# A change to a kernel

A Trainium2 kernel in raw Bass. Each change is traced through the code before it is run; then its result is given, and at the end why.

## The inputs

From the reference program:

~~~python
kernel_name = 'mk_decoder_postln_d4_seqx_r8_01f4f5'
~~~

The reference program's inputs, by name, type and shape:

~~~text
x: float32 [16, 128, 128]
ctx_1024: float32 [16, 128, 128]
mask_BxS2_bk1: bool [16, 128]
mask_BxS2_bk0: bool [16, 128]
L0_attn_Wq: float32 [128, 1024]
L0_attn_bq: float32 [1024]
L0_attn_Wkv: float32 [128, 256]
L0_attn_bkv: float32 [256]
L0_attn_Wo: float32 [1024, 128]
L0_xattn_Wq: float32 [128, 128]
L0_xattn_bq: float32 [128]
L0_xattn_Wk: float32 [128, 128]
L0_xattn_bk: float32 [128]
L0_xattn_Wv: float32 [128, 128]
L0_xattn_bv: float32 [128]
L0_xattn_Wo: float32 [128, 128]
L0_xattn_bo: float32 [128]
L0_ffn_router_w: float32 [8, 128]
L0_ffn_gate_w: float32 [8, 128, 256]
L0_ffn_gate_b: float32 [8, 256]
L0_ffn_up_w: float32 [8, 128, 256]
L0_ffn_up_b: float32 [8, 256]
L0_ffn_down_w: float32 [8, 256, 128]
L0_ffn_down_b: float32 [8, 128]
L1_attn_qkv_w: float32 [128, 384]
L1_attn_qkv_b: float32 [384]
L1_attn_proj_w: float32 [128, 128]
L1_attn_proj_b: float32 [128]
L1_attn_rel_bias: float32 [127, 16]
L1_xattn_Wq: float32 [128, 128]
L1_xattn_bq: float32 [128]
L1_xattn_Wk: float32 [128, 128]
L1_xattn_bk: float32 [128]
L1_xattn_Wv: float32 [128, 128]
L1_xattn_bv: float32 [128]
L1_xattn_Wo: float32 [128, 128]
L1_xattn_bo: float32 [128]
L1_ffn_We: float32 [8, 128, 128]
L1_ffn_be: float32 [8, 128]
L1_ffn_Wg: float32 [128, 8]
L1_ffn_bg: float32 [8]
L2_attn_W_Q: float32 [128, 128]
L2_attn_W_K: float32 [128, 128]
L2_attn_W_V: float32 [128, 128]
L2_attn_W_O: float32 [128, 128]
L2_xattn_Wq: float32 [128, 1024]
L2_xattn_Wkv: float32 [128, 2048]
L2_xattn_Wo: float32 [1024, 128]
L2_xattn_bo: float32 [128]
L2_ffn_w_gate: float32 [384, 128]
L2_ffn_w_up: float32 [384, 128]
L2_ffn_w_down: float32 [128, 384]
L3_attn_Wq: float32 [128, 128]
L3_attn_Wk: float32 [128, 128]
L3_attn_Wv: float32 [128, 128]
L3_attn_Wo: float32 [128, 128]
L3_xattn_g1: float32 [128]
L3_xattn_b1: float32 [128]
L3_xattn_g2: float32 [128]
L3_xattn_b2: float32 [128]
L3_xattn_Wq: float32 [128, 1024]
L3_xattn_Wkv: float32 [128, 2048]
L3_xattn_Wout: float32 [1024, 128]
L3_ffn_ln_gamma: float32 [128]
L3_ffn_ln_beta: float32 [128]
L3_ffn_fc1_q: int32 [128, 512]
L3_ffn_fc1_scales: float32 [1, 512]
L3_ffn_fc1_bias: float32 [512]
L3_ffn_fc2_q: int32 [512, 128]
L3_ffn_fc2_scales: float32 [4, 128]
L3_ffn_fc2_bias: float32 [128]
~~~

## The kernel

This version passes the check below. Parts that the changes do not touch are left out, as marked.

~~~python
from contextlib import ExitStack
import numpy as np
import concourse.bass as bass
from concourse import mybir
F32 = mybir.dt.float32
BF16 = mybir.dt.bfloat16
I32 = mybir.dt.int32
U8 = mybir.dt.uint8
ALU = mybir.AluOpType
ACT = mybir.ActivationFunctionType
AX = mybir.AxisListType
B, S, D = 16, 128, 128
G = 4
NIT = B // G
P = 128
EPS = 1e-5
NEG = -1e30
# ... lines 18 to 32 stand in the diff
UNITS = {"mqa": 2, "h8": 4, "h8r": 4, "moe": 8, "lin": 2, "h64c": 4, "h64m": 8, "ffn": 2}
SOFTMAX = ("mqa", "h8", "h8r", "h64m", "h64c")
STAGES = {
    "scores": tuple(UNITS),
    "negmax": ("mqa", "h8", "h8r", "h64m"),
    "clip": ("h64c",),
# ... lines 39 to 43 left out
    "pt_act": ("h64m",),
    "pt_dve": ("mqa", "h8", "h8r", "h64c"),
    "acc": ("moe", "lin", "ffn"),
# ... lines 47 to 51 left out
LOOP_A = [
    Layer("L0_attn", "mqa", mask="causal"),
    Layer("L0_xattn", "h8", mask="causal", ctx=True, bias=True, out_bias=True),
    Layer("L0_ffn", "moe"),
    Layer("L1_attn", "h8", mask="relpos", bias=True, out_bias=True),
    Layer("L1_xattn", "h8", ctx=True, bias=True, out_bias=True),
    Layer("L1_ffn", "lin"),
    Layer("L2_attn", "h8r", mask="causal"),
    Layer("L2_xattn", "h64c", ctx=True, out_bias=True),
# ... lines 61 to 63 left out
LOOP_C = [
    Layer("L3_attn", "h8r", mask="causal"),
    Layer("L3_xattn", "h64m", mask="keys"),
    Layer("L3_ffn", "ffn"),
]
class Plan:
    def __init__(self, layers, order=None):
        self.layers = layers
        self.steps = order or [(L, b) for L in range(len(layers)) for b in range(G)]
        self.before = {s: self.steps.index((L - 1, b)) for s, (L, b) in enumerate(self.steps) if L}
        self.units, self.first, self.last = [], [], []
        for s, (L, b) in enumerate(self.steps):
            self.first.append(len(self.units))
# ... lines 77 to 90 stand in the diff
                self.after.setdefault(2 * self.last[s] + half, []).append((what, s))
        self.uses = []
        for n in self.slots():
            for half in (0, 1):
                for what, s in self.after.get(2 * n + half, []):
                    if what == "output" and self.kind(s) in SOFTMAX:
                        self.uses.append((s, "y", "dve"))
                    if what == "turn":
                        self.uses.append((s, "xT", "act"))
            self.uses += self.early.get(n, [])
        normalised = [(half, s) for half in self.after for what, s in self.after[half] if what == "normalise"]
        assert sorted(normalised) == sorted(normalised, key=lambda x: x[1])
        self.at = {(s, name): u for u, (s, name, _) in enumerate(self.uses)}
    def rest(self, s):
        return 3 if self.kind(s) in SOFTMAX and not self.tight(s) else 2
    def tight(self, s):
        return self.kind(s) in ("mqa", "lin") or self.next_kind(s) in ("lin", "ffn")
# ... lines 108 to 118 left out
    def affine_next(self, s):
        return self.next_kind(s) in ("h64m", "ffn")
    def rest(self, s):
        tight = self.kind(s) in ("mqa", "lin") or self.next_kind(s) in ("lin", "ffn")
        if tight or self.kind(s) not in SOFTMAX:
            parts = [("output", 4), ("normalise", 6)]
        else:
            parts = [("output", 7), ("normalise", 9)]
        at = parts[-1][1]
        if self.affine_next(s):
            at += 2
            parts.append(("normalise_again", at))
        if self.next_kind(s):
# ... lines 132 to 138 stand in the diff
    def count(self, stage, n):
        return sum(self.kind(s) in STAGES[stage] for s, _ in self.units[:n + 1])
    def used_by(self, eng, u):
        return sum(e == eng for _, _, e in self.uses[:u + 1])
def heads_view(ap, n):
    return ap.rearrange("p (n k) -> p n k", n=n)
def over(ap, n):
    return ap.unsqueeze(1).to_broadcast([ap.shape[0], n, ap.shape[1]])
def along(ap, n):
    return ap.unsqueeze(2).to_broadcast([ap.shape[0], ap.shape[1], n])
def quantised_ffn(nc, sb, sem, scope, w, w_in, dram, cols, state, state_t, ident, neg_half, banks, q_in, fc1_q, fc2_q):
    NT, FC = B * S, 3
    QMAX = 32767.0
    wq = sb("wq", [P, 9, D], scope=scope)
    wr = sb("wr", [P, 9, D], scope=scope)
    wt = sb("wt", [P, 9, D], scope=scope)
# ... lines 155 to 157 left out
    xq = sb("xq", [P, B, D], scope=scope)
# ... lines 159 to 168 left out
    R = sb("b_r", [P, B, D], scope=scope)
# ... lines 170 to 179 left out
    with nc.Block() as block:
        @block.sync
        def _(sp):
# ... lines 183 to 188 left out
        def _(dve):
# ... lines 190 to 260 left out
            def stats(g):
# ... lines 262 to 264 left out
                dve.tensor_tensor(R[:, sl, :], heads_view(banks[u % 8][:, :], 4), state[:, sl, :], ALU.add).then_inc(down_taken, 1)
# ... lines 266 to 284 left out
        def _(pool):
# ... lines 286 to 299 left out
        def _(pe):
            pe.wait_ge(wq_ready, 1)
            for u in range(N_W):
                for j in range(3):
                    mm = pe.transpose(banks[u][:, j * P:(j + 1) * P], wr[:, 3 * u + j, :], ident)
                mm.then_inc(bank_full, 1)
            for t in range(N_X):
                pe.wait_ge(xq_ready, t + 1)
                for j in range(4):
                    mm = pe.transpose(banks[N_W + t][:, j * P:(j + 1) * P], xq[:, 4 * t + j, :], ident)
# ... lines 310 to 318 left out
            for g in range(4):
                u = N_W + N_X + N_H + g
                for j in range(4):
                    t = 4 * g + j
                    for c in range(FC):
                        mm = pe.matmul(banks[u % 8][:, j * D:(j + 1) * D], hid[:, c, t * S:(t + 1) * S], wt[:, 6 + c, :], start=c == 0, stop=c == FC - 1)
                mm.then_inc(bank_full, 1)
            for g in range(4):
                u = N_W + N_X + N_H + 4 + g
                pe.wait_ge(x_ready, g + 1)
                for j in range(4):
                    mm = pe.transpose(banks[u % 8][:, j * S:(j + 1) * S], state[:, 4 * g + j, :], ident)
                mm.then_inc(bank_full, 1)
        @block.scalar
        def _(act):
            for u in range(N_W):
                act.wait_ge(bank_full, u + 1)
                act.activation(wt[:, 3 * u:3 * u + 3, :], heads_view(banks[u][:, 0:3 * P], 3), ACT.Copy).then_inc(bank_taken, 1)
# ... lines 337 to 357 left out
            for g in range(4):
                u = N_W + N_X + N_H + 4 + g
                act.wait_ge(bank_full, u + 1)
                act.activation(state_t[:, 4 * g:4 * g + 4, :], heads_view(banks[u % 8][:, :], 4), ACT.Copy).then_inc(bank_taken, 1)
def decoder_kernel(nc, dram, out, cols):
    ctx = ExitStack()
    with ctx:
        def sb(name, shape, dt=F32, scope=ctx):
            return scope.enter_context(nc.sbuf_tensor(name, shape, dt))
        def sem(name):
            return ctx.enter_context(nc.semaphore(name))
# ... lines 369 to 389 left out
        score_bank = [ctx.enter_context(nc.psum_tensor(f"score_bank{i}", [P, 512], F32)) for i in range(3)]
# ... lines 391 to 393 left out
        const = sb("const", [P, sum(n for _, n in cols["const"].values())])
        ident = part(const, "const", "ident")
# ... lines 396 to 401 left out
        state = sb("state", [P, B, D])
        def run_loop(tag, plan, w, scope, last_loop, state_t=None):
            X = sb(tag + "x", [P, G, D], scope=scope)
            XT = sb(tag + "xt", [P, G, S], scope=scope)
            XR = sb(tag + "xr", [P, G, D], scope=scope)
            R = sb(tag + "r", [P, G, D], scope=scope)
            st6 = sb(tag + "st6", [P, G, 6], scope=scope)
# ... lines 409 to 415 stand in the diff
            rinv = sb(tag + "rinv", [P, 4, 4], scope=scope)
            OT = sb(tag + "ot", [P, 2, 8, S], scope=scope)
            QK = sb(tag + "qk", [P, 2, 2, S], scope=scope)
            RT2 = sb(tag + "rt", [P, 2, 2, S], scope=scope)
            Qg = sb(tag + "qg", [P, 2, 4, S], scope=scope)
            Km = sb(tag + "km", [P, 2, 4, S], scope=scope)
            Vm = sb(tag + "vm", [P, 2, 4, D], scope=scope)
            Qz = sb(tag + "qz", [P, 2, 8, 2, S], scope=scope)
# ... lines 424 to 430 stand in the diff
                CX = sb(tag + "cx", [P, G, D], scope=scope)
                LH = sb(tag + "lh", [P, G, D], scope=scope)
                st6b = sb(tag + "st6b", [P, G, 6], scope=scope)
                mv2 = sb(tag + "mv2", [P, G, 2], scope=scope)
# ... lines 435 to 438 left out
            else:
                CT = sb(tag + "ct", [P, G, S], scope=scope)
                Q8 = sb(tag + "q8", [P, 3, 8, S], scope=scope)
                K8 = sb(tag + "k8", [P, 3, S], scope=scope)
                V8 = sb(tag + "v8", [P, 3, D], scope=scope)
                mask_u8 = sb(tag + "mask_u8", [P, G, S], U8, scope=scope)
                clip_hi = sb(tag + "clip_hi", [P, G, S], scope=scope)
# ... lines 446 to 456 left out
            with nc.Block() as block:
                @block.vector
                def _(dve):
                    dve.memset(Km[:, :, :, :], 0.0)
                @block.gpsimd
                def _(pool):
# ... lines 463 to 466 left out
            names = [plan.layers[L].name for L, _ in plan.steps]
            def used(eng, s, name):
                u = plan.at[s, name]
# ... lines 470 to 473 left out
            def state_t_ready(eng, s):
                if s not in plan.before:
# ... lines 476 to 479 left out
                else:
                    after_reader(eng, plan.before[s], "xT")
            def state_ready(eng, s):
                if s not in plan.before:
# ... lines 484 to 487 left out
                else:
                    eng.wait_ge(sems["x_ready"], plan.before[s] + 1)
            def weights(eng, s):
                eng.wait_ge(w_in[names[s]], 16)
            def W(s, name):
                return part(w[names[s]], names[s], name)
            def routed(s):
                return sum(plan.kind(t) in ("moe", "lin") for t in range(s + 1))
            def second_of(n):
                s, i, kind, _ = plan.unit(n)
                return value_bank if kind in ("moe", "ffn") and i % 2 else second_bank
            def out_before(n):
                k = 0
                for m in range(min(n, plan.n)):
                    s, i, kind, _ = plan.unit(m)
                    k += kind in ("mqa", "h64c", "h64m") or (kind in ("h8", "h8r") and i == 3)
                return k
            with nc.Block() as block:
                @block.sync
                def _(sp):
# ... lines 508 to 520 left out
                def _(pe):
                    def open_use(s, name):
                        u = plan.at[s, name]
# ... lines 524 to 526 left out
                    def project(s, name):
# ... lines 528 to 531 left out
                        if name not in ("gateT", "biases") and kind != "h64m":
                            state_t_ready(pe, s)
                        kv = XT
                        if plan.layer(s).ctx and name != "q0" and name != "q1":
                            pe.wait_ge(sems["ctx_in"], 16)
                            kv = CT
                        xt = XT[:, b, :]
                        if kind == "mqa" and name != "kv":
                            for j in range(4):
                                h = 4 * int(name[1]) + j
                                mm = pe.matmul(bank[:, j * S:(j + 1) * S], W(s, "Wq")[:, h * P:(h + 1) * P], xt, start=True, stop=True)
# ... lines 543 to 545 left out
                        elif name == "qk":
                            pe.matmul(bank[:, 0:S], W(s, "Wq"), xt, start=True, stop=True)
                            mm = pe.matmul(bank[:, S:2 * S], W(s, "Wk"), kv[:, b, :], start=True, stop=True)
                            if kind == "h8r":
                                pe.matmul(bank[:, 2 * S:3 * S], W(s, "Wq_turned"), xt, start=True, stop=True)
                                mm = pe.matmul(bank[:, 3 * S:4 * S], W(s, "Wk_turned"), xt, start=True, stop=True)
                        elif name == "v":
                            mm = pe.matmul(bank[:, 0:D], kv[:, b, :], W(s, "Wv"), start=True, stop=True)
                        elif name == "router":
                            mm = pe.matmul(bank[:, 0:64], xt, W(s, "Wr"), start=True, stop=True)
                        elif name == "gateT":
                            pe.wait_ge(sems["route_ready"], routed(s))
                            mm = pe.transpose(bank[0:NE, 0:P], gatew[:, b, :], ident)
                        elif name == "biases":
                            after_reader(pe, s, "gateT")
                            mm = pe.matmul(bank[:, 0:D], gatewT[:, b, :], W(s, "be")[0:NE, :], start=True, stop=True)
                        elif kind == "h64c":
                            half = int(name[1])
                            for j in range(4):
                                c = 4 * half + j
                                to = bank[:, j * S:(j + 1) * S]
                                if name[0] == "q":
                                    mm = pe.matmul(to, W(s, "Wq")[:, c * P:(c + 1) * P], xt, start=True, stop=True)
                                if name[0] == "k":
                                    mm = pe.matmul(to, W(s, "Wk")[:, c * P:(c + 1) * P], CT[:, b, :], start=True, stop=True)
                            if name[0] == "v":
                                mm = pe.matmul(bank[:, :], CT[:, b, :], W(s, "Wv")[:, half * 512:(half + 1) * 512], start=True, stop=True)
                        else:
                            if name == "c":
                                pe.wait_ge(sems["ctx_norm"], 1)
                            else:
                                after_reader(pe, s, "c")
                                after_reader(pe, plan.before[s], "xT")
                                i = int(name[1])
                            if name == "c":
                                mm = pe.transpose(bank[:, 0:S], CX[:, b, :], ident)
                            elif name[0] == "q":
                                for j in range(4):
                                    c = 4 * i + j
                                    mm = pe.matmul(bank[:, j * S:(j + 1) * S], W(s, "Wq")[:, c * P:(c + 1) * P], KV[:, b, 1, :], start=True, stop=True)
                            elif name[0] == "k":
                                for j in range(2):
                                    c = 2 * i + j
                                    mm = pe.matmul(bank[:, j * 256:(j + 1) * 256], W(s, "Wk")[:, c * P:(c + 1) * P],
                                                   KV[:, b, :, :].rearrange("p a k -> p (a k)"), start=True, stop=True)
                            else:
                                mm = pe.matmul(bank[:, :], KV[:, b, i // 2, :], W(s, "Wv")[:, (i % 2) * 512:(i % 2 + 1) * 512], start=True, stop=True)
                        mm.then_inc(sems["proj_ready"], 1)
                    def scores(n):
                        s, i, kind, b = plan.unit(n)
                        bank = score_bank[n % 3]
                        if n >= 3:
                            k3 = plan.unit(n - 3)[2]
                            done = {"moe": ("gate_done", "gate"), "lin": ("acc_done", "acc"), "ffn": ("silu_done", "silu"),
                                    "h64c": ("clip_done", "clip")}.get(k3, ("exp_done", "exp"))
                            pe.wait_ge(sems[done[0]], plan.count(done[1], n - 3))
                        if i == 0:
                            if kind in SOFTMAX:
                                for name, _, _ in EARLY[kind]:
                                    if name[0] != "v":
                                        after_reader(pe, s, name)
                            if kind in ("moe", "lin"):
# ... lines 608 to 610 left out
                            if kind in ("h8", "h8r"):
                                pe.wait_ge(sems["masked"], (1 + sum(plan.kind(t) in ("h8", "h8r") for t in range(s))))
                            if kind == "h64m" and b == 0:
# ... lines 614 to 623 left out
                        elif mask == "relpos":
                            pe.matmul(bank[:, :], ident, W(s, "relpos")[:, i * 512:(i + 1) * 512], start=True, stop=False)
                        if kind == "mqa":
                            for j in range(4):
                                mm = pe.matmul(bank[:, j * S:(j + 1) * S], Q8[:, plan.ring(s, 3), 4 * i + j, :], K8[:, plan.ring(s, 3), :], start=False, stop=j == 3)
                        elif kind in ("h8", "h8r"):
                            mm = pe.matmul(bank[:, :], Qg[:, plan.ring(s, 2), i, :], Km[:, plan.ring(s, 2), :, :].rearrange("p j k -> p (j k)"), start=mask is None, stop=True)
                        elif kind == "h64c":
                            for j in range(4):
                                mm = pe.matmul(bank[:, j * S:(j + 1) * S], Qz[:, plan.ring(s, 2), 2 * i + j // 2, j % 2, :], K64[:, plan.ring(s, 2), 2 * i + j // 2, :], start=True, stop=True)
                        elif kind == "h64m":
                            for j in range(2):
                                mm = pe.matmul(bank[:, j * 256:(j + 1) * 256], Qz[:, plan.ring(s, 2), i, j, :], K64[:, plan.ring(s, 2), i, :], start=False, stop=j == 1)
                        elif kind == "moe":
                            for j in range(4):
                                c = (2 * i + j % 2) * P
                                mm = pe.matmul(bank[:, j * S:(j + 1) * S], W(s, "gate_w" if j < 2 else "up_w")[:, c:c + P], XT[:, b, :], start=True, stop=True)
                        elif kind == "lin":
                            mm = pe.matmul(bank[:, :], XT[:, b, :], W(s, "We")[:, i * 512:(i + 1) * 512], start=True, stop=True)
# ... lines 643 to 647 left out
                    def second(n):
                        s, i, kind, b = plan.unit(n)
# ... lines 650 to 652 left out
                        before = [k for k in range(n) if plan.unit(k)[2] in STAGES["second"] and second_of(k) is bank]
                        if before:
                            kb = plan.unit(before[-1])[2]
                            stage = "acc" if kb in ("moe", "ffn") else "pt_act" if kb in STAGES["pt_act"] else "pt_dve"
                            pe.wait_ge(sems["acc_done" if stage == "acc" else stage], plan.count(stage, before[-1]))
                        if bank is value_bank and out_before(n):
                            pe.wait_ge(sems["out_taken"], out_before(n))
# ... lines 660 to 675 stand in the diff
                        if kind not in SOFTMAX:
                            return
                        stage = "pt_act" if kind in STAGES["pt_act"] else "pt_dve"
                        if i == 0:
                            for name, _, _ in EARLY[kind]:
# ... lines 681 to 690 left out
                        if kind == "mqa":
                            mm = pe.matmul(value_bank[:, :], V8[:, plan.ring(s, 3), :], pt, start=True, stop=True)
                        elif kind in ("h8", "h8r"):
                            for j in range(4):
                                mm = pe.matmul(value_bank[32 * j:32 * j + 32, 0:S], Vm[:, plan.ring(s, 2), i, 32 * j:32 * j + 32], pt[:, j * S:(j + 1) * S], start=i == 0, stop=i == 3)
                        elif kind == "h64c":
# ... lines 697 to 707 left out
                    def output(s):
                        bank = open_use(s, "y")
                        pe.wait_ge(sems["out_taken"], out_before(plan.last[s] + 1))
                        chunks = 1 if plan.kind(s) in ("h8", "h8r") else 8
                        for c in range(chunks):
                            mm = pe.matmul(bank[:, 0:D], OT[:, plan.ring(s, 2), c, :], W(s, "Wo")[:, c * D:(c + 1) * D], start=c == 0, stop=c == chunks - 1)
                        mm.then_inc(sems["proj_ready"], 1)
                    def turn(s):
                        b = plan.steps[s][1]
                        bank = open_use(s, "xT")
                        if plan.affine_next(s):
                            pe.wait_ge(sems["norm2_ready"], 1 + sum(plan.affine_next(t) for t in range(s)))
                            mm = pe.transpose(bank[:, 0:S], LH[:, b, :], ident)
                        else:
                            pe.wait_ge(sems["x_ready"], s + 1)
                            mm = pe.transpose(bank[:, 0:S], X[:, b, :], ident)
                        mm.then_inc(sems["proj_ready"], 1)
                    def after(half):
                        for what, s in plan.after.get(half, []):
                            if what == "output" and plan.kind(s) in SOFTMAX:
                                output(s)
                            if what == "turn":
# ... lines 730 to 737 stand in the diff
                            values(n - 1)
                        after(2 * n + 1)
                        for s, name, _ in plan.early.get(n, []):
                            project(s, name)
                @block.scalar
                def _(act):
                    def take(s, name):
                        kind, b = plan.kind(s), plan.steps[s][1]
                        u = plan.at[s, name]
                        bank = proj_bank[u % N_PROJ]
                        act.wait_ge(sems["proj_ready"], u + 1)
                        if name == "qk":
                            if b == 0:
                                weights(act, s)
                            act.activation(QK[:, plan.ring(s, 2), 0, :], bank[:, 0:S], ACT.Identity, bias=W(s, "bq"))
                            for j in range(4):
                                rows = slice(32 * j, 32 * j + 32)
                                op = act.activation(Km[rows, plan.ring(s, 2), j, :], bank[rows, S:2 * S], ACT.Identity, bias=W(s, "bk")[rows, :])
# ... lines 756 to 762 left out
                        elif name[0] == "q":
                            half = int(name[1])
                            for j in range(2):
                                op = act.activation(Qz[64 * j:64 * j + 64, plan.ring(s, 2), 4 * half:4 * half + 4, j, :],
                                                    heads_view(bank[64 * j:64 * j + 64, :], 4), ACT.Copy, scale=0.125)
# ... lines 768 to 770 left out
                        else:
                            to = plan.next_kind(s)
                            if to == "h64m":
# ... lines 774 to 785 left out
                    def front(n):
                        s, i, kind, b = plan.unit(n)
                        if kind in SOFTMAX:
                            heads, width = (2, 256) if kind == "h64m" else (4, S)
                            if kind == "h64c":
                                act.wait_ge(sems["clip_done"], plan.count("clip", n))
# ... lines 792 to 798 stand in the diff
                                    op = act.activation(p, score_bank[n % 3][:, j * width:(j + 1) * width], ACT.Exp,
                                                        bias=negmax[:, n % 4, j:j + 1], accum_out=rsum[:, n % 4, j:j + 1])
                            op.then_inc(sems["exp_done"], 1)
                        elif kind == "moe":
                            if i == 0 and b == 0:
                                weights(act, s)
                            act.wait_ge(sems["scores_ready"], n + 1)
                            for j in range(2):
                                op = act.activation(HS[:, n % 3, j, :], score_bank[n % 3][:, j * S:(j + 1) * S], ACT.Silu,
                                                    bias=W(s, "gate_b")[:, 2 * i + j:2 * i + j + 1])
                            op.then_inc(sems["silu_done"], 1)
# ... lines 810 to 816 stand in the diff
                        kind = plan.unit(n)[2]
                        if kind in STAGES["pt_act"]:
                            act.wait_ge(sems["second_ready"], plan.count("second", n))
                            m = plan.count("second", n) - 1
                            act.activation(PT[:, n % 2, :], second_of(n)[:, :], ACT.Copy).then_inc(sems["pt_act"], 1)
                    def outs(n):
                        s, i, kind, b = plan.unit(n)
                        if kind in ("h8", "h8r") and i < 3 or kind not in SOFTMAX:
                            return
                        act.wait_ge(sems["values_ready"], plan.count("values", n))
                        if kind == "mqa":
                            if i == 0 and b == 0:
                                weights(act, s)
                            op = act.activation(OT[:, plan.ring(s, 2), 4 * i:4 * i + 4, :], heads_view(value_bank[:, :], 4), ACT.Identity, bias=W(s, "bkv")[:, 1:2])
                        elif kind == "h8" and plan.layer(s).bias:
                            op = act.activation(OT[:, plan.ring(s, 2), 0, :], value_bank[:, 0:S], ACT.Identity, bias=W(s, "bv"))
                        elif kind == "h8r":
                            op = act.activation(OT[:, plan.ring(s, 2), 0, :], value_bank[:, 0:S], ACT.Copy)
                        elif kind == "h64c":
                            op = act.activation(OT[:, plan.ring(s, 2), 2 * i:2 * i + 2, :], heads_view(value_bank[:, 0:2 * S], 2), ACT.Copy)
# ... lines 837 to 843 left out
                    def after(half):
                        for what, s in plan.after.get(half, []):
                            if what == "turn":
                                take(s, "xT")
                    if last_loop:
# ... lines 849 to 856 stand in the diff
                            outs(n - 1)
                        after(2 * n + 1)
                        for s, name, eng in plan.early.get(n, []):
                            if eng == "act":
# ... lines 861 to 864 left out
                def _(dve):
# ... lines 866 to 870 left out
                    def take(s, name):
                        kind, b = plan.kind(s), plan.steps[s][1]
                        u = plan.at[s, name]
                        bank = proj_bank[u % N_PROJ]
                        dve.wait_ge(sems["proj_ready"], u + 1)
                        if kind == "mqa" and name != "kv":
                            half = int(name[1])
                            op = dve.tensor_tensor(Q8[:, plan.ring(s, 3), 4 * half:4 * half + 4, :], heads_view(bank[:, :], 4), qpe[:, 4 * half:4 * half + 4, :], ALU.add)
                        elif kind == "mqa":
                            dve.scalar_tensor_tensor(K8[:, plan.ring(s, 3), :], bank[:, 0:S], D ** -0.5, kpe[:, :], ALU.mult, ALU.add)
                            op = dve.tensor_copy(V8[:, plan.ring(s, 3), :], bank[:, S:2 * S])
                        elif name == "qk":
                            if b == 0:
                                weights(dve, s)
                            dve.tensor_tensor(QK[:, plan.ring(s, 2), :, :], heads_view(bank[:, 0:2 * S], 2), over(W(s, "cos"), 2), ALU.mult)
                            op = dve.tensor_tensor(RT2[:, plan.ring(s, 2), :, :], heads_view(bank[:, 2 * S:4 * S], 2), over(W(s, "sin"), 2), ALU.mult)
                        elif name == "v":
                            op = dve.tensor_tensor(Vm[:, plan.ring(s, 2), :, :], over(bank[:, 0:D], 4), value_pick, ALU.mult)
                        elif name == "router":
                            if b == 0:
                                weights(dve, s)
                            if kind == "lin":
                                op = dve.tensor_tensor(lg[:, b, :], bank[:, 0:NE], W(s, "bg"), ALU.add)
                            else:
                                op = dve.tensor_copy(lg[:, b, :], bank[:, 0:NE])
                        elif name == "biases":
                            state_ready(dve, s)
                            op = dve.tensor_tensor(R[:, b, :], bank[:, 0:D], X[:, b, :], ALU.add)
                        elif name[0] == "k":
                            i = int(name[1])
                            n = 4 if kind == "h64c" else 2
                            op = dve.tensor_copy(K64[:, plan.ring(s, 2), n * i:n * i + n, :], heads_view(bank[:, :], n))
# ... lines 903 to 906 left out
                        if name == "qk":
# ... lines 908 to 915 left out
                    def rank_experts(s):
                        b = plan.steps[s][1]
                        mine, other = along(lg[:, b, :], NE), over(lg[:, b, :], NE)
# ... lines 919 to 931 left out
                    def front(n):
                        s, i, kind, b = plan.unit(n)
                        bank = score_bank[n % 3]
                        if kind in STAGES["negmax"]:
                            heads = 2 if kind == "h64m" else 4
                            dve.wait_ge(sems["scores_ready"], n + 1)
                            dve.tensor_reduce(negmax[:, n % 4, 0:heads], heads_view(bank[:, :], heads), axis=AX.X, op=ALU.max, negate=True).then_inc(sems["negmax_ready"], 1)
                        elif kind == "h64c":
# ... lines 940 to 951 stand in the diff
                        s, i, kind, b = plan.unit(n)
                        if kind in SOFTMAX:
                            heads = 2 if kind == "h64m" else 4
                            dve.wait_ge(sems["exp_done"], plan.count("exp", n))
                            dve.reciprocal(rinv[:, n % 4, 0:heads], rsum[:, n % 4, 0:heads]).then_inc(sems["rsum_ready"], 1)
                    def back(n):
                        s, i, kind, b = plan.unit(n)
                        if kind in STAGES["pt_dve"]:
                            m = plan.count("second", n) - 1
                            dve.wait_ge(sems["second_ready"], m + 1)
                            dve.tensor_copy(PT[:, n % 2, :], second_of(n)[:, :]).then_inc(sems["pt_dve"], 1)
                        elif kind in STAGES["acc"]:
                            k = plan.count("acc", n)
                            if i == 0 and kind == "ffn":
                                dve.wait_ge(sems["acc_start"], 1 + sum(plan.kind(t) == "ffn" for t in range(s)))
                            elif i == 0:
                                after_reader(dve, s, "biases")
                            else:
                                dve.wait_ge(sems["acc_done"], k - 1)
                            if kind == "lin":
                                dve.wait_ge(sems["scores_ready"], n + 1)
                                for j in range(4):
                                    e = 4 * i + j
                                    op = dve.scalar_tensor_tensor(R[:, b, :], score_bank[n % 3][:, j * D:(j + 1) * D], gatew[:, b, e:e + 1], R[:, b, :], ALU.mult, ALU.add)
                                    if j < 3:
                                        link(op)
                            else:
                                m = plan.count("second", n) - 1
                                dve.wait_ge(sems["second_ready"], m + 1)
                                by = gatew[:, b, i:i + 1] if kind == "moe" else 0.5
                                op = dve.scalar_tensor_tensor(R[:, b, :], second_of(n)[:, 0:D], by, R[:, b, :], ALU.mult, ALU.add)
                            op.then_inc(sems["acc_done"], 1)
                    def add_and_stats(s):
                        b, kind = plan.steps[s][1], plan.kind(s)
                        if kind in SOFTMAX:
                            u = plan.at[s, "y"]
# ... lines 988 to 992 left out
                            dve.tensor_tensor(R[:, b, :], proj_bank[u % N_PROJ][:, 0:D], (XR if plan.layer(s).out_bias else X)[:, b, :], ALU.add).then_inc(sems["proj_by_dve"], 1)
                            after_reader(dve, s, "y")
                        else:
                            dve.wait_ge(sems["acc_done"], plan.count("acc", plan.last[s]))
# ... lines 997 to 1015 left out
                    def after(half):
                        for what, s in plan.after.get(half, []):
# ... lines 1018 to 1042 left out
                    else:
                        dve.wait_ge(sems["mask_in"], 16)
                        dve.tensor_scalar(clip_hi[:, :, :], mask_u8[:, :, :], 10.0, -5.0, ALU.mult, ALU.add).then_inc(sems["keymask_ready"], 1)
                    for n in plan.slots():
# ... lines 1047 to 1057 stand in the diff
                            if eng == "dve":
                                take(s, name)
                        for s in plan.choice.get(n, []):
                            rank_experts(s)
                @block.gpsimd
                def _(pool):
# ... lines 1064 to 1068 left out
                    def spread(s):
                        if plan.kind(s) == "h8r":
                            pool.wait_ge(sems["rope_ready"], 1 + sum(plan.kind(t) == "h8r" for t in range(s)))
                        else:
                            after_reader(pool, s, "qk")
                        pool.tensor_tensor(Qg[:, plan.ring(s, 2), :, :], over(QK[:, plan.ring(s, 2), 0, :], 4), along(head_scale, S), ALU.mult).then_inc(sems["masked"], 1)
                    def residual(s):
# ... lines 1076 to 1079 left out
                        pool.tensor_tensor(XR[:, b, :], X[:, b, :], W(s, "bo"), ALU.add).then_inc(sems["resid_ready"], 1)
# ... lines 1081 to 1083 left out
                        link(pool.tensor_tensor(R[:, b, :], X[:, b, :], half_b2[:, :], ALU.add))
                        pool.tensor_tensor(R[:, b, :], R[:, b, :], X[:, b, :], ALU.add).then_inc(sems["acc_start"], 1)
                    def probabilities(n):
                        s, i, kind, b = plan.unit(n)
# ... lines 1088 to 1094 stand in the diff
                            b = plan.steps[s][1]
                            if what == "output":
                                pool.wait_ge(sems["var_ready"], s + 1)
                                pool.tensor_tensor(rstd[:, b:b + 1], ve[:, b:b + 1], neg_half[:, 0:1], ALU.pow).then_inc(sems["rstd_ready"], 1)
                            if what == "normalise" and plan.affine_next(s):
                                pool.wait_ge(sems["stat2_ready"], 1 + sum(plan.affine_next(t) for t in range(s)))
                                pool.tensor_tensor(rstd2[:, b:b + 1], ve2[:, b:b + 1], neg_half[:, 0:1], ALU.pow).then_inc(sems["rstd2_ready"], 1)
                    if last_loop:
                        pool.wait_ge(sems["ctx_stats"], 1)
                        pool.tensor_tensor(rstd2[:, :], ve2[:, :], neg_half[:, :], ALU.pow).then_inc(sems["ctx_rstd"], 1)
# ... lines 1105 to 1121 stand in the diff
        with ExitStack() as scope:
            w = {}
            for layer in LOOP_A:
                w[layer.name] = sb("w_" + layer.name, [P, sum(n for _, n in cols[layer.name].values())], scope=scope)
            qpe = sb("qpe", [P, 8, S], scope=scope)
            kpe = sb("kpe", [P, S], scope=scope)
            with nc.Block() as block:
                @block.sync
                def _(sp):
# ... lines 1131 to 1134 left out
                def _(dve):
                    dve.wait_ge(w_in["const"], 16)
                    dve.tensor_copy(ident_b[:, :], ident)
                    dve.tensor_copy(causal_b[:, :, :], over(part(const, "const", "causal"), 4))
                @block.gpsimd
                def _(pool):
# ... lines 1141 to 1144 left out
                    pool.tensor_tensor(qpe[:, :, :], over(pe_t, 8), along(part(w["L0_attn"], "L0_attn", "bq"), S), ALU.add)
                    pool.tensor_scalar(kpe[:, :], pe_t, part(w["L0_attn"], "L0_attn", "bkv")[:, 0:1], D ** -0.5, ALU.add, ALU.mult)
            run_loop("a_", Plan(LOOP_A, ORDER_A), w, scope, False)
        with ExitStack() as scope:
            w = {}
            for layer in LOOP_C:
                w[layer.name] = sb("w_" + layer.name, [P, sum(n for _, n in cols[layer.name].values())], scope=scope)
# ... lines 1152 to 1155 left out
            fc2 = sb("fc2", [P, 4, D], scope=scope)
            half_b2 = sb("half_b2", [P, D], scope=scope)
            state_t = sb("state_t", [P, B, S], scope=scope)
            with ExitStack() as own:
                quantised_ffn(nc, sb, sem, own, w, w_in, dram, cols, state, state_t, ident, neg_half,
                              score_bank + [second_bank, value_bank] + proj_bank, q_in, fc1_q, fc2_q)
            with nc.Block() as block:
                @block.vector
                def _(dve):
# ... lines 1165 to 1168 left out
                    dve.scalar_tensor_tensor(fc2[:, :, :].rearrange("p c d -> p (c d)"), fc2_q[:, :], -128.0, part(ffn, "L3_ffn", "fc2_s"), ALU.add, ALU.mult)
# ... lines 1170 to 1182 left out
def constants():
# ... lines 1184 to 1191 left out
    ang = pos * np.exp(f(-np.log(10000.0)) * np.arange(0, D, 2, dtype=f) / f(D))[None, :]
    pe = np.zeros((S, D), f)
    pe[:, 0::2], pe[:, 1::2] = np.sin(ang), np.cos(ang)
    return [("ident", np.eye(P, dtype=f)), ("group", group), ("vpick", vpick), ("lower", lower), ("causal", causal), ("pe", pe.T)]
def laid_out(i):
# ... lines 1197 to 1216 left out
    for n in ("L0_xattn", "L1_xattn"):
        packs[n] = [(k, i[f"{n}_{k}"]) for k in ("Wq", "Wk", "Wv", "Wo")] + [(k, column(i[f"{n}_{k}"])) for k in ("bq", "bk", "bv")] + [("bo", row(i[f"{n}_bo"]))]
    packs["L0_ffn"] = [("Wr", padded(i["L0_ffn_router_w"].T, 64)),
                       ("gate_w", i["L0_ffn_gate_w"].transpose(1, 0, 2).reshape(P, -1)), ("up_w", i["L0_ffn_up_w"].transpose(1, 0, 2).reshape(P, -1)),
                       ("down_w", chunks(i["L0_ffn_down_w"].reshape(-1, D))),
                       ("gate_b", column(i["L0_ffn_gate_b"].reshape(-1))), ("up_b", column(i["L0_ffn_up_b"].reshape(-1))), ("be", rows_below(i["L0_ffn_down_b"]))]
    qkv, qkv_b = i["L1_attn_qkv_w"], i["L1_attn_qkv_b"]
    packs["L1_attn"] = [("Wq", qkv[:, 0:D]), ("Wk", qkv[:, D:2 * D]), ("Wv", qkv[:, 2 * D:]), ("Wo", i["L1_attn_proj_w"]),
                        ("bq", column(qkv_b[0:D])), ("bk", column(qkv_b[D:2 * D])), ("bv", column(qkv_b[2 * D:])), ("bo", row(i["L1_attn_proj_b"])),
                        ("relpos", relpos.reshape(P, 4, 4, S).transpose(0, 2, 1, 3).reshape(P, -1))]
    packs["L1_ffn"] = [("Wr", padded(i["L1_ffn_Wg"], 64)), ("We", i["L1_ffn_We"].transpose(1, 0, 2).reshape(P, -1)), ("be", rows_below(i["L1_ffn_be"])), ("bg", row(i["L1_ffn_bg"]))]
    for n, turned, q, c, s in (("L2_attn", turn2, "W_", cos2, sin2), ("L3_attn", turn3, "W", cos3, sin3)):
        wq, wk, wv, wo = (i[f"{n}_{q}{k}"].T for k in (("Q", "K", "V", "O") if q == "W_" else ("q", "k", "v", "o")))
# ... lines 1230 to 1267 left out
~~~

## The check

Each version is built for the chip and then run in the instruction-level simulator with its race detector on. The run must end, and the outputs must be finite and agree with the reference within bounds. A version can fail by a data race, a semaphore race, a deadlock, NaN or inf, wrong values, a read of memory that it has not written, or a refusal by the build. The simulator fills memory that was never written with NaN and refuses most reads of bytes that still belong to an earlier tile.

## Change 1, to the kernel above

~~~diff
--- before.py
+++ after.py
@@ -18,15 +18,16 @@
 MAGIC = 1.5 * 2.0 ** 23
 NE = 8
 N_PROJ = 3
+AHEAD = 3
 WINDOW = 64
 EARLY = {
-    "mqa": [("q0", 4, "dve"), ("q1", 4, "dve"), ("kv", 4, "dve")],
-    "h8": [("qk", 6, "act"), ("v", 4, "dve")],
-    "h8r": [("qk", 6, "dve"), ("v", 4, "dve")],
+    "mqa": [("q0", 5, "dve"), ("q1", 5, "dve"), ("kv", 5, "dve")],
+    "h8": [("qk", 7, "act"), ("v", 4, "dve")],
+    "h8r": [("qk", 7, "dve"), ("v", 4, "dve")],
     "moe": [("router", 24, "dve"), ("gateT", 6, "act"), ("biases", 5, "dve")],
     "lin": [("router", 24, "dve"), ("gateT", 6, "act"), ("biases", 5, "dve")],
-    "h64c": [("q0", 6, "act"), ("q1", 6, "act"), ("k0", 5, "dve"), ("k1", 5, "dve"), ("v0", 4, "act"), ("v1", 4, "dve")],
-    "h64m": [("c", 9, "act"), ("q0", 8, "act"), ("q1", 8, "act"), ("k0", 7, "dve"), ("k1", 7, "dve"), ("k2", 6, "dve"), ("k3", 6, "dve"),
+    "h64c": [("q0", 7, "act"), ("q1", 7, "act"), ("k0", 6, "dve"), ("k1", 6, "dve"), ("v0", 4, "act"), ("v1", 4, "dve")],
+    "h64m": [("c", 10, "act"), ("q0", 9, "act"), ("q1", 9, "act"), ("k0", 8, "dve"), ("k1", 8, "dve"), ("k2", 7, "dve"), ("k3", 7, "dve"),
              ("v0", 5, "act"), ("v1", 5, "dve"), ("v2", 4, "act"), ("v3", 4, "dve")],
     "ffn": [],
 }
@@ -77,14 +78,18 @@
             self.units += [(s, i) for i in range(UNITS[layers[L].kind])]
             self.last.append(len(self.units) - 1)
         self.n = len(self.units)
+        self.spread = {}
         self.choice = {}
         self.early, self.after = {}, {}
         for s in range(len(self.steps)):
             for name, ahead, eng in EARLY[self.kind(s)]:
-                made = self.last[self.before[s]] + dict(self.rest(self.before[s]))["turn"] // 2 if s in self.before else -6
+                made = self.last[self.before[s]] + dict(self.rest(self.before[s]))["turn"] // 2 if s in self.before else -8
                 if name in ("gateT", "biases"):
                     made += 2 + (name == "biases")
                 self.early.setdefault(max(self.first[s] - ahead, made), []).append((s, name, eng))
+                if name == "qk":
+                    at = max(self.first[s] - ahead, made)
+                    self.spread.setdefault(max(at, min(at + 1, self.first[s] - AHEAD - 1)), []).append(s)
                 if name == "gateT":
                     self.choice.setdefault(max(self.first[s] - ahead, made) - 2, []).append(s)
             for what, half in self.rest(s):
@@ -132,7 +137,7 @@
             parts.append(("turn", at if tight else at + 2))
         return parts
     def slots(self):
-        return range(-6, self.n + 7)
+        return range(-10, self.n + 7)
     def unit(self, n):
         s, i = self.units[n]
         return s, i, self.kind(s), self.steps[s][1]
@@ -409,7 +414,7 @@
             mv = sb(tag + "mv", [P, G, 2], scope=scope)
             ve = sb(tag + "ve", [P, G], scope=scope)
             rstd = sb(tag + "rstd", [P, G], scope=scope)
-            Pb = sb(tag + "probs", [P, 3, 512], scope=scope)
+            Pb = sb(tag + "probs", [P, 4, 512], scope=scope)
             PT = sb(tag + "probs_t", [P, 2, 512], scope=scope)
             negmax = sb(tag + "negmax", [P, 4, 4], scope=scope)
             rsum = sb(tag + "rsum", [P, 4, 4], scope=scope)
@@ -424,7 +429,7 @@
             nkeys = 2 * S if last_loop else S
             K64 = sb(tag + "k64", [P, 2, 8, nkeys], scope=scope)
             V64 = sb(tag + "v64", [P, 2, nkeys // S, 1024], scope=scope)
-            H = sb(tag + "h", [P, 3, 2, S], scope=scope)
+            H = sb(tag + "h", [P, 4, 2, S], scope=scope)
             HS = sb(tag + "hs", [P, 3, 2, S], scope=scope)
             if last_loop:
                 KV = sb(tag + "kv", [P, G, 2, S], scope=scope)
@@ -660,16 +665,16 @@
                         if kind in SOFTMAX:
                             pe.wait_ge(sems["norm_done"], plan.count("norm", n))
                             for j in range(4):
-                                mm = pe.transpose(bank[:, j * S:(j + 1) * S], Pb[:, n % 3, j * S:(j + 1) * S], ident)
+                                mm = pe.transpose(bank[:, j * S:(j + 1) * S], Pb[:, n % 4, j * S:(j + 1) * S], ident)
                         elif kind == "moe":
                             pe.wait_ge(sems["gate_done"], plan.count("gate", n))
                             for j in range(2):
                                 c = (2 * i + j) * D
-                                mm = pe.matmul(bank[:, 0:D], H[:, n % 3, j, :], W(s, "down_w")[:, c:c + D], start=j == 0, stop=j == 1)
+                                mm = pe.matmul(bank[:, 0:D], H[:, n % 4, j, :], W(s, "down_w")[:, c:c + D], start=j == 0, stop=j == 1)
                         else:
                             pe.wait_ge(sems["silu_done"], plan.count("silu", n))
                             for j in range(2):
-                                mm = pe.matmul(bank[:, 0:D], H[:, n % 3, j, :], fc2[:, 2 * i + j, :], start=j == 0, stop=j == 1)
+                                mm = pe.matmul(bank[:, 0:D], H[:, n % 4, j, :], fc2[:, 2 * i + j, :], start=j == 0, stop=j == 1)
                         mm.then_inc(sems["second_ready"], 1)
                     def values(n):
                         s, i, kind, b = plan.unit(n)
@@ -730,8 +735,8 @@
                                 turn(s)
                     for n in plan.slots():
                         after(2 * n)
-                        if 0 <= n + 2 < plan.n:
-                            scores(n + 2)
+                        if 0 <= n + AHEAD < plan.n:
+                            scores(n + AHEAD)
                         if 0 <= n < plan.n:
                             second(n)
                         if 0 <= n - 1 < plan.n:
@@ -792,7 +797,7 @@
                             else:
                                 act.wait_ge(sems["negmax_ready"], plan.count("negmax", n))
                             for j in range(heads):
-                                p = Pb[:, n % 3, j * width:(j + 1) * width]
+                                p = Pb[:, n % 4, j * width:(j + 1) * width]
                                 if kind == "h64c":
                                     op = act.activation(p, p, ACT.Exp, accum_out=rsum[:, n % 4, j:j + 1])
                                 else:
@@ -810,7 +815,7 @@
                         elif kind == "ffn":
                             act.wait_ge(sems["scores_ready"], n + 1)
                             for j in range(2):
-                                op = act.activation(H[:, n % 3, j, :], score_bank[n % 3][:, j * S:(j + 1) * S], ACT.Silu,
+                                op = act.activation(H[:, n % 4, j, :], score_bank[n % 3][:, j * S:(j + 1) * S], ACT.Silu,
                                                     bias=W(s, "fc1_b")[:, 2 * i + j:2 * i + j + 1])
                             op.then_inc(sems["silu_done"], 1)
                     def turned(n):
@@ -849,8 +854,8 @@
                         act.activation(XT[:, :, :], state_t[:, bass.ds(it * G, G), :], ACT.Copy).then_inc(sems["state_in_act"], 1)
                     for n in plan.slots():
                         after(2 * n)
-                        if 0 <= n + 2 < plan.n:
-                            front(n + 2)
+                        if 0 <= n + AHEAD < plan.n:
+                            front(n + AHEAD)
                         if 0 <= n < plan.n:
                             turned(n)
                         if 0 <= n - 1 < plan.n:
@@ -940,12 +945,12 @@
                             if i == 0 and b == 0:
                                 dve.wait_ge(sems["keymask_ready"], 1)
                             dve.wait_ge(sems["scores_ready"], n + 1)
-                            dve.scalar_tensor_tensor(heads_view(Pb[:, n % 3, :], 4), heads_view(bank[:, :], 4), -5.0, over(clip_hi[:, b, :], 4),
+                            dve.scalar_tensor_tensor(heads_view(Pb[:, n % 4, :], 4), heads_view(bank[:, :], 4), -5.0, over(clip_hi[:, b, :], 4),
                                                      ALU.max, ALU.min).then_inc(sems["clip_done"], 1)
                         elif kind == "moe":
                             dve.wait_ge(sems["silu_done"], plan.count("silu", n))
                             for j in range(2):
-                                op = dve.scalar_tensor_tensor(H[:, n % 3, j, :], bank[:, (2 + j) * S:(3 + j) * S], W(s, "up_b")[:, 2 * i + j:2 * i + j + 1],
+                                op = dve.scalar_tensor_tensor(H[:, n % 4, j, :], bank[:, (2 + j) * S:(3 + j) * S], W(s, "up_b")[:, 2 * i + j:2 * i + j + 1],
                                                               HS[:, n % 3, j, :], ALU.add, ALU.mult)
                             op.then_inc(sems["gate_done"], 1)
                     def inverse(n):
@@ -1047,11 +1052,13 @@
                         for s in plan.choice.get(n - 1, []):
                             choose(s)
                         after(2 * n)
-                        if 0 <= n + 2 < plan.n:
-                            front(n + 2)
-                        if 0 <= n + 1 < plan.n:
-                            inverse(n + 1)
-                        if 0 <= n < plan.n:
+                        if 0 <= n < plan.n and plan.unit(n)[2] == "lin":
+                            back(n)
+                        if 0 <= n + AHEAD < plan.n:
+                            front(n + AHEAD)
+                        if 0 <= n + AHEAD - 1 < plan.n:
+                            inverse(n + AHEAD - 1)
+                        if 0 <= n < plan.n and plan.unit(n)[2] != "lin":
                             back(n)
                         after(2 * n + 1)
                         for s, name, eng in plan.early.get(n, []):
@@ -1088,7 +1095,7 @@
                         if kind in SOFTMAX:
                             heads = 2 if kind == "h64m" else 4
                             pool.wait_ge(sems["rsum_ready"], plan.count("norm", n))
-                            p = heads_view(Pb[:, n % 3, :], heads)
+                            p = heads_view(Pb[:, n % 4, :], heads)
                             pool.tensor_tensor(p, p, along(rinv[:, n % 4, 0:heads], 512 // heads), ALU.mult).then_inc(sems["norm_done"], 1)
                     def after(half):
                         for what, s in plan.after.get(half, []):
@@ -1105,17 +1112,16 @@
                     for n in plan.slots():
                         after(2 * n)
                         for s in range(len(plan.steps)):
-                            if plan.first[s] - 2 == n:
+                            if plan.first[s] - AHEAD == n:
                                 if plan.layer(s).out_bias:
                                     residual(s)
                                 if plan.kind(s) == "ffn":
                                     start_sum(s)
-                        if 0 <= n + 1 < plan.n:
-                            probabilities(n + 1)
+                        if 0 <= n + AHEAD - 1 < plan.n:
+                            probabilities(n + AHEAD - 1)
                         after(2 * n + 1)
-                        for s, name, _ in plan.early.get(n - 1, []):
-                            if name == "qk":
-                                spread(s)
+                        for s in plan.spread.get(n, []):
+                            spread(s)
             nc.all_engine_barrier(sems_to_clear=body_range)
             iters.__exit__(None, None, None)
         a_names = ["const"] + [layer.name for layer in LOOP_A]
~~~

### Trace

1. The hunks, in order.
 - `AHEAD = 3` is new. EARLY leads grow by one for mqa, the `qk` of h8/h8r, the q and k of h64c, and c, q and k of h64m.
 - Plan: `self.spread` is new, and the default `made` goes from -6 to -8.
 - `slots()` now starts at -10.
 - `Pb` and `H` go from 3 to 4 slots. Every printed index becomes `n % 4`. `HS` stays at 3 slots.
 - PE: `scores(n + AHEAD)`. ACT: `front(n + AHEAD)`.
 - DVE: `front(n+3)`, `inverse(n+2)`, and `back` of a lin unit is moved before `front`.
 - Pool: residual at `first - AHEAD`, `probabilities(n+2)`, and spread read from `plan.spread`.
 - `score_bank` stays at 3 banks; `negmax`, `rsum` and `rinv` stay at 4 slots.

2. Score banks. `scores(m)` runs in slot m-3 on PE and, for m >= 3, waits for the consumer of unit m-3. For softmax that is `exp_done` of m-3. ACT's `front(m-3)` runs in ACT slot m-6, so it is earlier. For moe it is `gate_done` of m-3, from DVE `front(m-3)` in DVE slot m-6.
 For lin it is `acc_done` at `count("acc", m-3)`, which comes from DVE `back(m-3)` in DVE slot m-3, the same slot number as the PE wait.
 Does this close a cycle? In DVE slot n = m-3, `front(n+3)` may wait on `scores_ready` of m, and that needs `back(n)` of lin. The diff puts lin's `back(n)` before `front(n+AHEAD)`. It waits `scores_ready >= n+1`, which PE issued in slot n-3. No cycle there.

3. What precedes lin's `back(n)` in its slot? `choose` and `after(2n)` do. At i == 0 it waits `after_reader(dve, s, "biases")`, whose take is DVE's own early entry in a slot no later than first-5 unless `made` dominates. `made` for biases is last[before] + turn//2 + 3.
 For a step that ends at unit e with a lin next, tight gives parts 4, 6 and turn 6, so `made` = e+3, plus 3 for biases = e+6. With first[s] >= e+7 the take lies before `back`; otherwise it would come after `back`, in the same slot at the earliest. ORDER_A is not printed, so that distance is unseen; the old code also took biases at slot end, after `back(n)` in slot n. The biases condition is therefore unchanged by the move inside the slot.

4. The ffn score bank: `silu_done` of m-3 comes from ACT `front`, slot m-6. h64c: `clip_done` of m-3 comes from DVE `front`. Both are earlier.

5. Is the early material ready before the earlier scores? `scores(first)` now runs in PE slot first-3, before that slot's early projections.
 - mqa: q0, q1 and kv at lead 5 are projected at the end of slot first-5 and taken by DVE there, one slot clear.
 - h8/h8r: `qk` at first-7, taken in the same slot.
 - h64c: q at -7, k at -6. h64m: c -10, q -9, k -8 and -7.
 - ffn has no early entry; its scores need XT from the turn.
 These hold only if `first - ahead >= made`. For h8 after a non-tight softmax, the output half is 7, normalise 9, turn 11, so `made` = e+5. Needing `made` <= first-4 gives first >= e+9.
 If steps interleave as round robin over G = 4 batches, the gap from the last unit of (L-1,b) to the first of (L,b) is the units of three other steps. Three h8 steps give 12 units, so first = e+13, first-7 = e+6 >= e+5: the early slot is exactly first-7.
 mqa to h8: units per step are 2, three mqa steps give 6, so first = e+7; mqa is tight, turn 6, `made` = e+3 = first-4. Then `scores(first)` in slot first-3 comes after it on PE.

6. Is `spread` in time at that tight place? at = first-4, `min(at+1, first-4)` = first-4, max is first-4. Pool issues spread in its slot first-4, after `after(2n+1)`. PE `scores(first)` at slot first-3 waits `masked`. ACT's take of `qk` is at the end of ACT slot first-4, and its `front(first)` comes in slot first-3.
 Pool before spread in slot first-4 runs `probabilities(first-2)`, which needs `rsum_ready` from DVE `inverse(first-2)`. That needs `exp_done` of first-2, issued in ACT slot first-5, from `scores(first-2)` in PE slot first-5. No cycle. For the regular case at = first-7 and spread is at first-6.

7. Does Pool order of spreads match the `masked` counts? The wait is 1 plus the number of h8/h8r steps before s. Spread slots are max(at, min(at+1, first-4)); at is monotone along steps unless `made` jumps, and the lists are appended in s order. If at(s) = first-7 the spread sits at first-6, and a later step with larger first sits no earlier. Order is kept.

8. Probability slots. `Pb[n%4]` is written by ACT `front(m)` in slot m-3 (or DVE's clip for h64c). The previous tenant is m-4, last read by PE's transposes in `second(m-4)`, PE slot m-4. What orders the writer after those transposes?
 ACT waits `negmax_ready` of m, hence `scores_ready` of m, issued in PE slot m-3, after `second(m-4)`. TensorE completes matmuls in program order, as the Trainium skill states, so `scores_ready` >= m+1 implies `second(m-4)` is done. h64c's clip waits `scores_ready` of m as well. This is the old chain with 3 slots: `scores(m)` in slot m-2 after `second(m-3)`.

9. `H[n%4]`: DVE writes it in `front(m)` after `silu_done` of m, itself after `scores_ready` of m, so `second(m-4)` has completed. The ffn case is the same. `HS[n%3]`: ACT writes m in slot m-3, while DVE read m-3 in `front(m-3)`. `scores(m)` waited `gate_done` of m-3 when unit m-3 is moe, and ACT waits `scores_ready` of m. Closed.

10. `rsum[n%4]` is written by ACT exp of m while the reader of m-4 is DVE reciprocal `inverse(m-4)`. DVE `inverse(m-4)` ran in slot m-6; ACT waits `negmax_ready` of m, produced in DVE slot m-3, later on the same queue. For h64c `clip_done` plays that part. `rinv[n%4]`: DVE writes m in slot m-2; Pool read m-4 in `probabilities(m-4)`. `exp_done` of m follows `scores(m)`, after `second(m-4)`, which waited `norm_done` of m-4. `negmax[n%4]`: DVE writes after `scores(m)`, whose wait at m-1 covered `exp_done` of m-4. Closed.

11. Rings. Early data taken one slot sooner may overtake a reader. mqa's `Q8` ring is 3: step s rewrites step s-3's slot, taken at first-5. The reader is scores of step s-3, last unit first-5 with 2 units per step, issued in PE slot first-8. PE's projection follows at first-5, so `proj_ready` orders it.
 `QK`/`Qg`/`Km` ring 2: step s-2's last h8 unit is first-5, scored at slot first-8; the projection at first-7 follows in PE order. With lead 7 this is one slot clear. Pool `Qg` writes follow the take of `qk`. `QK` read by the spread of s-2 precedes that step's scores.
 `Vm` leads are unchanged: V at first-4 after `values(first-5)`, PE slot first-4, issued before the early part.
 `Qz`/`K64`: h64c q at first-7 with units 4: scores of first-5 at slot first-8, clear. h64m, 8 units, ring 2: step s-2's last unit is first-9, scored at first-12, before q at -9. Closed.

12. Projection use order. `self.uses` is rebuilt from `slots()` and `early`, and PE, ACT and DVE walk the same lists, so `proj_ready` counts agree. Slots from -10 cover the default `made` of -8. The first mqa step: max(0-5,-8) = -5. A first h8r: -7, spread at max(-7, min(-6,-4)) = -6. Nothing falls below -10.

13. Residual on Pool at first-3 writes `XR[b]`, after waiting on lines left out. Its `X[b]` comes from normalise of (L-1,b), at half up to 9, e+4 or so; first-3 for h8 after mqa is e+4, and mqa's normalise is at half 6, e+3. No blocking cycle shows: `probabilities(first-1)` follows in the same slot and serves later work. ffn's `start_sum(s)` likewise: the previous h64m is tight, so e+3 against first-3, which is e+4 at the least.

14. Pool's `probabilities(n+2)` waits `norm`, DVE `inverse(n+2)` in DVE slot n, after `front(n+3)`. That front needs `scores(n+3)`, PE slot n, before `second(n)`. PE's score wait needs exp of n, long done. No cycle. Space: `Pb` grows 2 KiB and `H` 1 KiB per partition; the total cannot be formed.

15. Forecast: the riskiest new access is the write to `Pb[:, n % 4]` three units ahead; `scores_ready` of the unit, issued after `second` of the tenant four back, closes it. The lin reorder closes the one visible cycle. What remains is unseen order data, chiefly ORDER_A at tight transitions. A pass is expected.

Verdict before the run: it passes the check (chance of passing: 77 in 100).

### Result

The version failed with a data race.

~~~text
RaceCondition: Single-core race (core 0)
WRITE(a_v8) without proper synchronization with prior op READ(a_v8) which is PE instruction #84, but this WRITE is only synchronized with PE instructions through #74.
Prior Instruction I-267 :  PE Matmult wait:S[body_out_taken]>=1 out=[dt.float32@value_bank_set:[[512, 128], [1, 512]]] in=[dt.float32@a_probs_t_set+512:[[1024, 128], [1, 512]], dt.float32@a_v8_set:[[384, 128], [1, 128]]] start_tensor_calc=True stop_tensor_calc=True tile_size=(128, 128) tile_position=(0, 0)  update:S[body_values_ready]++1
Current Instruction I-3456 : DVE TensorCopy out=[dt.float32@a_v8_set:[[384, 128], [1, 128]]] in=[dt.float32@proj_bank2_set+128:[[512, 128], [1, 128]]]  update:S[body_proj_by_dve]++1
~~~

## Trying a fix

DVE's `tensor_copy` into `V8` (I-3456, the `kv` take) is ordered only behind PE instruction #74, while #84 (I-267) may still read that slot. The read takes `Pb`'s transpose from `PT` slot 1, `V8` slot 0, and waits `out_taken` >= 1: it is `values(1)`, step 0's last unit. The next tenant of ring 3 is the fourth mqa step; with two units per step, likely from the unprinted order, `first` is 6. Lead 5 projects and takes `kv` in slot 1, yet PE issues `values(1)` in slot 2, so `proj_ready` does not cover it. Step 11 of the trace cleared only `Q8`. The line at fault is the mqa entry of `EARLY`. `kv` must be projected after `values(first - 5)`, in slot first-4; a fourth ring slot would cost space. Other V leads remain late enough.

~~~diff
--- before.py
+++ after.py
@@ -22,5 +22,5 @@
 WINDOW = 64
 EARLY = {
-    "mqa": [("q0", 5, "dve"), ("q1", 5, "dve"), ("kv", 5, "dve")],
+    "mqa": [("q0", 5, "dve"), ("q1", 5, "dve"), ("kv", 4, "dve")],
     "h8": [("qk", 7, "act"), ("v", 4, "dve")],
     "h8r": [("qk", 7, "dve"), ("v", 4, "dve")],
~~~

At lead 4 PE issues `values(first - 5)` in slot first-4 before projecting `kv`, so DVE's `proj_ready` wait covers the old reader. The take still precedes `scores(first)`, which PE issues in slot first-3. `plan.uses` is rebuilt with the same order for every engine, no count is written by hand, and no space is added. The remaining risk is a second fault at a later layer change under the unprinted `ORDER_A`. Chance of passing: 86 in 100.

The patched version passed the check.

The pass confirms that `kv` at lead 4 closes the race and that no second fault shows under this check; the patched version was not run on a chip. It cures the fault and gives up only `kv`'s extra slot of lead: `q0`, `q1` and `AHEAD = 3` stay. The order of the mqa steps, and "Other V leads remain late enough", rest on left-out lines, `ORDER_A` and `ring`. No run tested the other hunks alone.

## Why change 1 failed

The rule, from code and message, is that where the old reader is on another engine, a wait of the writer or a draining barrier that both engines join must cover it. Here the `kv` take waits only for `proj_ready`, so PE must issue the reader before the projection that makes that increment; a wait on the reader's own increment would also order it. TensorE matmuls complete in program order (the Trainium skill). The old lead of 4 kept that order for `V8`. A chip could be harmed: the skill calls unsynchronised access between engines a real hazard, and unit 1 could multiply by step 3's values.

The trace in hindsight. Step 11 went wrong. For mqa it checked "`Q8` ring is 3" only: its reader is `scores`, issued in PE slot first-8. That holds for `Q8` and also `K8`. It does not hold for `V8`, which the same `kv` entry fills and `values` reads four slots later.

The step then made the right comparison for `Vm`, "V at first-4 after `values(first-5)`, PE slot first-4", where the lead had not changed, and did not put mqa's new 5 into it. Step 5 read lead 5 as "one slot clear" of the scores, looking at earliness only.

The printed `if 0 <= n - 1 < plan.n:` with `values(n - 1)`, the early loop behind it, and `UNITS` giving mqa 2 would have shown first-5 against first-4. Step 15 named the write to `Pb` as riskiest, though step 8 had ordered it; the patched version passed with that write unchanged.

To carry over. When a lead for early work grows, check every ring buffer that the entry fills against the last stage that reads it. Where the reader runs on the engine whose increment releases the write, compare their issue order; otherwise find the wait that covers the reader. One entry such as `kv` can fill buffers read in different stages.
